# A change to a kernel

A Trainium2 kernel in raw Bass. Each change is traced through the code before it is run; then its result is given, and at the end why.

## The inputs

From the reference program:

~~~python
kernel_name = 'mk_vit_tower_postln_d2_tok_img1024_r4_d89858'
~~~

The reference program's inputs, by name, type and shape:

~~~text
x: float32 [16, 96, 96, 3]
L0_tok_W_proj: float32 [256, 768]
L0_tok_b_proj: float32 [256]
L0_tok_pos_emb: float32 [36, 256]
L0_attn_Wk: float32 [256, 256]
L0_attn_Wq: float32 [256, 256]
L0_attn_Wv: float32 [256, 256]
L0_attn_Wu: float32 [256, 256]
L0_attn_kln_w: float32 [16]
L0_attn_kln_b: float32 [16]
L0_attn_qln_w: float32 [16]
L0_attn_qln_b: float32 [16]
L0_ffn_cn_w1: float32 [256, 256]
L0_ffn_cn_b1: float32 [256]
L0_ffn_cn_w2: float32 [256, 128]
L0_ffn_cn_b2: float32 [128]
L0_ffn_cn_w3: float32 [128, 64]
L0_ffn_cn_b3: float32 [64]
L0_ffn_cn_w4: float32 [64, 1]
L0_ffn_cn_b4: float32 [1]
L0_ffn_gc_w1: float32 [256, 128]
L0_ffn_gc_b1: float32 [128]
L0_ffn_gc_w2: float32 [128, 64]
L0_ffn_gc_b2: float32 [64]
L0_ffn_gc_w3: float32 [64, 1]
L0_ffn_gc_b3: float32 [1]
L0_ffn_adaptive_range: float32 [1]
L1_attn_Wq: float32 [256, 256]
L1_attn_bq: float32 [256]
L1_attn_Wk: float32 [256, 256]
L1_attn_bk: float32 [256]
L1_attn_Wv: float32 [256, 256]
L1_attn_bv: float32 [256]
L1_attn_Wo: float32 [256, 256]
L1_attn_bo: float32 [256]
L1_ffn_Wr: float32 [256, 64]
L1_ffn_br: float32 [64]
L1_ffn_Wup: float32 [64, 256, 64]
L1_ffn_bup: float32 [64, 64]
L1_ffn_Wgate: float32 [64, 256, 64]
L1_ffn_bgate: float32 [64, 64]
L1_ffn_Wdown: float32 [64, 64, 256]
L1_ffn_bdown: float32 [64, 256]
~~~

## The kernel

This version passes the check below. Parts that the changes do not touch are left out, as marked.

~~~python
from contextlib import ExitStack
import numpy as np
import concourse.bass as bass
from concourse import mybir
F32 = mybir.dt.float32
F32R = mybir.dt.float32r
ALU = mybir.AluOpType
ACT = mybir.ActivationFunctionType
AX = mybir.AxisListType
P = 128
B, SEQ, E = 16, 36, 256
NT = B * SEQ
HALF = NT // 2
EC = E // P
KD = 768 // P
HEADS, HD = 16, 16
HPC = P // HD
QP = 64
QT = NT // 4
POOL_HEADS = (2,0)
DVE_HEADS = 5
PAIRS = B // 2
TRI = 3
NTRI = 6
TT, TTN = 96, 6
NX, XH = 64, 64
XP = NX // 2
GROUP = 64
NG = NT // GROUP
NGH = (NG + 1) // 2
BUDGET = NG * 16
EPS = 1e-5
NEG = -1e30
CYCLES = 3
WU = 2 * XP
WS = 4
HS = 4
HEAD = 1
LAG = 2
AHEAD = 3
TURN = {"scores": 6, "shift": 40, "sums": 48, "groups": 51, "selected": 65, "counts": 74, "total": 98}
FB = 3
FP = 2
CST = {}
# ... lines 45 to 47 left out
    def put(name, a):
        nonlocal at
        full = np.zeros((P, a.shape[1]), np.float32)
        full[:a.shape[0]] = a
        CST[name] = (at, a.shape[1])
        parts.append(full)
        at += a.shape[1]
# ... lines 55 to 75 left out
    half = HD // 2
# ... lines 77 to 82 left out
CONST = _constants()
PAR = ["kln_w", "kln_b", "qln_w", "qln_b", "b_proj", "b_proj1", "cn_b1", "cn_b11", "cn_b2", "cn_b3", "cn_b4",
       "gc_b1", "gc_b2", "gc_b3", "ar", "bq", "bq1", "bk", "bk1", "bv", "bv1", "bo", "bo1"]
PCOL = {n: i for i, n in enumerate(PAR)}
NPAR = len(PAR)
SHUFFLE = [p - 8 if p % 16 >= 8 else p + 8 for p in range(32)]
def build(nc, d, out):
    ctx = ExitStack()
    with ctx:
        def sb(name, shape, dt=F32):
            return ctx.enter_context(nc.sbuf_tensor(name, shape, dt))
        def sem(name):
            return ctx.enter_context(nc.semaphore(name))
        ps = ctx.enter_context(nc.psum_tensor("ps", [P, 8, 512], F32))
# ... lines 97 to 105 left out
        w_in = into[:, 4 * EC * E:].rearrange("p (u c n) -> p u c n", c=EC, n=P)
# ... lines 107 to 109 left out
        wr = sb("wr", [P, EC, NX])
# ... lines 111 to 114 left out
        wdown = sb("wdown", [P, XP, E])
        ha = sb("ha", [P, EC, NT])
# ... lines 117 to 120 left out
        kc = res
        def part(area, at, *shape, rows=P):
            n = int(np.prod(shape))
            flat = area[0:rows, at:at + n]
            if len(shape) == 1:
                return flat
            axes = "abcd"[:len(shape)]
            return flat.rearrange(f"p ({' '.join(axes)}) -> p {' '.join(axes)}",
                                  **{x: k for x, k in zip(axes[1:], shape[1:])})
# ... lines 130 to 132 left out
        kb = part(big, 0, EC, HPC, NT)
# ... lines 134 to 138 left out
        scal = sb("scal", [P, 2, HPC])
# ... lines 140 to 161 left out
        lg = part(tmp, 0, TTN, NX, rows=TT)
# ... lines 163 to 192 left out
        fs_dram = nc.dram_tensor("fs_dram", (NX, NT), F32, kind="Internal").ap()
# ... lines 194 to 199 left out
        before = xc[:].rearrange("p c n -> p (c n)")[:, 0:2 * NT - NX]
        parts = nc.alloc_sbuf_tensor_at("parts", [P, 2 * EC * NT + WS * 2 * E], F32R, offset=big_at + 4 * 2 * nk * HALF)
        x_hi = parts[:, 0:EC * NT].rearrange("p (c n) -> p c n", c=EC)
        x_lo = parts[:, EC * NT:2 * EC * NT].rearrange("p (c n) -> p c n", c=EC)
        w_parts = parts[:, 2 * EC * NT:].rearrange("p (s part n) -> p s part n", s=WS, part=2)
# ... lines 205 to 209 left out
        def C(name, rows=P):
            a, n = CST[name]
            return cst[0:rows, a:a + n]
        def par_col(name, rows=P):
            return par[0:rows, PCOL[name]:PCOL[name] + 1]
# ... lines 215 to 225 left out
        s_ld_in = sem("s_ld_in")
        s_ld_down = sem("s_ld_down")
# ... lines 228 to 246 left out
        s_kb2_ready = sem("s_kb2_ready")
# ... lines 248 to 250 left out
        s_khat_ready = sem("s_khat_ready")
# ... lines 252 to 254 left out
        s_scal_ready = sem("s_scal_ready")
# ... lines 256 to 274 left out
        s_var_psum = sem("s_var_psum")
        s_sdn_ready = sem("s_sdn_ready")
        s_x_ready = sem("s_x_ready")
# ... lines 278 to 295 left out
        s_lg_psum = sem("s_lg_psum")
# ... lines 297 to 316 left out
        s_ug_psum = sem("s_ug_psum")
        s_ug_ready = sem("s_ug_ready")
        s_hh_ready = sem("s_hh_ready")
        s_xhi_ready = sem("s_xhi_ready")
        s_xlo_ready = sem("s_xlo_ready")
        s_whi_ready = sem("s_whi_ready")
        s_wlo_ready = sem("s_wlo_ready")
# ... lines 324 to 326 left out
        s_y_psum = sem("s_y_psum")
# ... lines 328 to 338 left out
        def hs_(half):
            return slice(half * HALF, (half + 1) * HALF)
        def split(ap):
            return ap.rearrange("p (b t) -> p b t", t=SEQ)
        @block.sync
        def _(sp):
# ... lines 345 to 361 left out
            sp.dma_start(into[:, 4 * EC * E:], d["w_in"]).then_inc(s_ld_in, 16)
            sp.dma_start(wdown[:], d["wdown"]).then_inc(s_ld_down, 16)
            sp.wait_ge(s_u_psum, 2)
            sp.dma_start(wa1[:], d["wa1"]).then_inc(s_ld_a1, 16)
# ... lines 366 to 377 left out
            for i in range(TTN):
                sp.wait_ge(s_out_ready, i + 1)
                sp.dma_start(out[i * TT:(i + 1) * TT, :], ofin[:, i, :]).then_inc(s_stored, 16)
            sp.wait_ge(s_stored, 16 * TTN)
        cw1 = cw[:, 0:2 * E].rearrange("p (c n) -> p c n", c=EC)
        cw2 = cw[:, 2 * E:2 * E + 2 * P].rearrange("p (c n) -> p c n", c=EC)
# ... lines 384 to 388 left out
        def layer_in(layer):
            return ha if layer == 0 else hb
        def outputs_of(i):
            if i == PAIRS:
                return ((PAIRS - 2, 3 * P), (PAIRS - 1, 0))
            return ((i - 2, 3 * P),) if i >= 2 else ()
        def values_of(layer):
            return hb if layer == 0 else ha
        def pass_io(cy):
            return [(hb, res), (res, xc), (xc, res)][cy]
        @block.tensor
        def _(pe):
            def proj(w, x, bank, half_first=True):
                for half in range(2):
                    for c in range(EC):
                        for k in range(EC):
                            ins = pe.matmul(ps[:, bank + 2 * c + half, 0:HALF], w[:, k, c * P:(c + 1) * P],
                                            x[:, k, hs_(half)], start=(k == 0), stop=(k == EC - 1))
                return ins
# ... lines 408 to 424 left out
            def mean(n, half):
                pe.wait_ge(s_r_ready, 2 * n + half + 1)
                for c in range(EC):
                    ins = pe.matmul(ps[:, 6 + half, 0:HALF], C("all_mean"), res[:, c, hs_(half)],
                                    start=(c == 0), stop=(c == EC - 1))
                ins.then_inc(s_mean_psum, 1)
            def variance(n, half):
                pe.wait_ge(s_sqn_ready, 2 * n + half + 1)
                for c in range(EC):
                    ins = pe.matmul(ps[:, 3 * half, 0:HALF], C("all_mean"), sq[:, c, hs_(half)],
                                    start=(c == 0), stop=(c == EC - 1))
                ins.then_inc(s_var_psum, 1)
            def attention(layer):
                x = layer_in(layer)
                w = wa0 if layer == 0 else wa1
                def project_values(half):
                    if layer == 0:
                        pe.wait_ge(s_ld_a0v, 16)
                        pe.wait_ge(s_khat_ready if half else s_kcopy, 2 if half else 1)
                    else:
                        pe.wait_ge(s_qb_ready, 2 * half + 2)
                    for c in range(EC):
                        for k in range(EC):
                            ins = pe.matmul(ps[:, 2 + c if layer == 0 else 4 + half + 2 * c, 0:HALF],
                                            w[:, 2, k, c * P:(c + 1) * P], x[:, k, hs_(half)],
                                            start=(k == 0), stop=(k == EC - 1))
                    ins.then_inc(s_vt_psum, 1)
                def back(m):
                    pe.wait_ge(s_hrs_ready, m + 1)
                    pe.wait_ge(s_vt_ready, 1)
                    for t in (0, 2, 1, 3):
                        if t == 1:
                            pe.wait_ge(s_back_first, 2 * m + 2)
                        for c in range(EC):
                            ins = pe.matmul(ps[:, 4 * m + 2 * (t // 2) + c, (t % 2) * QT:(t % 2 + 1) * QT],
                                            C("head_back")[32 * t:32 * t + 32, c * P:(c + 1) * P],
                                            hrs[32 * t:32 * t + 32, m], start=True, stop=True)
                        ins.then_inc(s_back_psum if t % 2 else s_back_first, 1)
# ... lines 463 to 484 left out
                else:
                    pe.wait_ge(s_ld_a1, 16)
                    for half in range(2):
                        pe.wait_ge(s_x_ready, 3 + half)
                        for m, psum in ((1, s_k1_psum), (0, s_q1_psum)):
                            for c in range(EC):
                                for k in range(EC):
                                    ins = pe.matmul(ps[:, 4 * (1 - m) + 2 * c + half, 0:HALF],
                                                    wa1[:, m, k, c * P:(c + 1) * P], x[:, k, hs_(half)],
                                                    start=(k == 0), stop=(k == EC - 1))
                            ins.then_inc(psum, 1)
                    for half in range(2):
                        project_values(half)
                def scores(n, i):
                    if i == PAIRS // 2 - 1:
                        pe.wait_ge(s_q_ready, 2 * layer + 2)
                    if i == PAIRS // 2:
                        pe.wait_ge(s_kb2_ready, 2 + layer)
                    if i == 1 and layer == 0:
                        pe.wait_ge(s_vt_ready, 2)
                    if i >= 2:
                        pe.wait_ge(s_s_read if layer == 0 else s_sub_ready, n - 1)
                    for j in range(2):
                        b = 2 * i + j
                        for c in range(EC):
                            ins = pe.matmul(ps[QP * j:QP * j + QP, 2 * (i % 2) + c, 0:HPC * SEQ],
                                            qt[:, c, b * SEQ:b * SEQ + QP], kb[:, c, :, b * SEQ:(b + 1) * SEQ],
                                            start=True, stop=True)
                    ins.then_inc(s_s_psum, 1)
                def values(n, i):
                    if i == 0:
                        pe.wait_ge(s_qhat_ready if layer == 0 else s_qb_ready, 2 + 2 * layer)
                    if n:
                        pe.wait_ge(s_vm_ready, n)
                    for j in range(2):
                        pe.wait_ge(s_xr_ready, 2 * n + j + 1)
                        for c in range(EC):
                            ins = pe.transpose(ps[0:TRI * SEQ, 6, j * E + c * P:j * E + c * P + P], xr[:, j, c, :], ident)
                    ins.then_inc(s_v_psum, 1)
# ... lines 524 to 541 left out
                def weigh(n):
                    pe.wait_ge(s_pt_ready, n + 1)
                    pe.wait_ge(s_vm_ready, n + 1)
                    if n:
                        pe.wait_ge(s_o_ready, n)
                    for j in range(2):
                        for t in range(NTRI):
                            a, b_ = TRI * HD * t, min(TRI * HD * (t + 1), E)
                            ins = pe.matmul(ps[QP * j:QP * j + QP, 7, a:b_], pt[:, n % 2, t, QP * j:QP * j + QP],
                                            vm[:, n % 2, j, a:b_], start=True, stop=True)
                    ins.then_inc(s_o_psum, 1)
                def project_out(half):
                    for c in range(EC):
                        for k in range(EC):
                            ins = pe.matmul(ps[:, 2 * half + c, 0:HALF], w[:, 3, k, c * P:(c + 1) * P],
                                            cx[:, k, hs_(half)], start=(k == 0), stop=(k == EC - 1))
                    ins.then_inc(s_u_psum, 1)
# ... lines 559 to 583 left out
            def global_net(layer):
                if layer == 1:
                    pe.wait_ge(s_ld_gc, 16)
                    pe.wait_ge(s_gsum_ready, 1)
                    pe.wait_ge(s_l1r, 1)
                    for k in range(EC):
                        ins = pe.matmul(ps[:, 1, 320:320 + B], gw1[:, k, :], gsum[:, k, :],
                                        start=(k == 0), stop=(k == EC - 1))
                    ins.then_inc(s_g1p, 1)
                elif layer == 2:
                    pe.wait_ge(s_g1r, 1)
                    pe.matmul(ps[0:64, 1, 336:336 + B], gw2, gg1[:], start=True, stop=True).then_inc(s_g2p, 1)
                else:
                    pe.wait_ge(s_g2r, 1)
                    pe.matmul(ps[:, 1, 352:352 + B], gw3, gg2[:], start=True, stop=True).then_inc(s_g3p, 1)
            pe.wait_ge(s_ld_cn, 16)
            for cy in range(CYCLES):
                xin, _ = pass_io(cy)
                for half in range(2):
                    u = 2 * cy + half
                    if cy == 0:
                        pe.wait_ge(s_x_ready, half + 1)
                    else:
                        pe.wait_ge(s_f_ready, u - 1)
# ... lines 608 to 637 left out
            def route(step):
                if step == "scores":
                    pe.wait_ge(s_sc_ready, 1)
                    for i in range(TTN // 2):
                        ins = pe.transpose(ps[:, 3, i * TT:(i + 1) * TT],
                                           sc[:, i, :, :].rearrange("p h e -> p (h e)"), ident[0:TT, 0:TT])
                    ins.then_inc(s_tr_psum, 1)
                elif step == "shift":
                    pe.wait_ge(s_srt_ready, 1)
                    pe.matmul(ps[0:NX, 2, 0:HALF], ident[:, NX:P], srt[:], start=True, stop=True).then_inc(s_sh_psum, 1)
                elif step == "sums":
                    pe.wait_ge(s_st_ready, 1)
                    pe.matmul(ps[:, 1, 0:2 * NG], both, st[:], start=True, stop=True).then_inc(s_st_psum, 1)
                elif step == "groups":
                    pe.wait_ge(s_dg_ready, 1)
                    for j, bank in enumerate((0, 2)):
                        pe.matmul(ps[:, bank, 0:HALF], C("ones", NX),
                                  dg[:].rearrange("p g e -> p (g e)")[:, hs_(j)], start=True, stop=True)\
                          .then_inc(s_g_psum, 1)
                elif step == "selected":
                    pe.wait_ge(s_d_ready, 2)
                    pe.matmul(ps[:, 1, 0:NG], C("same_expert"), sel[:], start=True, stop=True).then_inc(s_d_psum, 1)
                elif step == "counts":
                    pe.wait_ge(s_cnt_ready, nk)
                    pe.matmul(ps[0:NX, 2, 0:nk], C("same_expert")[:, 0:NX], cnt[:, 0:nk], start=True, stop=True)
                    pe.matmul(ps[NX:P, 2, 0:nk], C("same_expert")[:, NX:P], cnt[:, 0:nk], start=True, stop=False)
                    pe.matmul(ps[NX:P, 2, 0:nk], ident[0:NX, 0:NX], cnt[0:NX, nk:2 * nk], start=False, stop=True)\
                      .then_inc(s_cnt_psum, 1)
                elif step == "total":
                    pe.wait_ge(s_mk_ready, 1)
                    pe.matmul(ps[:, 3, 0:HALF], C("same_half"), msc[:], start=True, stop=True).then_inc(s_sum_psum, 1)
            pe.wait_ge(s_ld_wr, 32)
            pe.wait_ge(s_x_ready, 6)
            for i in range(TTN):
                for k in range(EC):
                    ins = pe.matmul(ps[0:TT, 3, i * NX:(i + 1) * NX], ha[:, k, i * TT:(i + 1) * TT], wr[:, k, :],
                                    start=(k == 0), stop=(k == EC - 1))
            ins.then_inc(s_lg_psum, 1)
            pe.wait_ge(s_xhi_ready, 1)
            pe.wait_ge(s_xlo_ready, 1)
            for u in range(WU):
                pe.wait_ge(s_whi_ready, u + 1)
                pe.wait_ge(s_wlo_ready, u + 1)
                if u >= 2:
                    pe.wait_ge(s_ug_ready, u - 1)
                for half in range(2):
                    for step, at in TURN.items():
                        if at == 2 * u + half:
                            route(step)
                    for k in range(EC):
                        for w_part, x_part in ((0, x_hi), (0, x_lo), (1, x_hi)):
                            ins = pe.matmul(ps[:, 4 + 2 * (u % 2) + half, 0:HALF],
                                            w_parts[:, u % WS, w_part, k * P:(k + 1) * P], x_part[:, k, hs_(half)],
                                            start=(k == 0 and w_part == 0 and x_part is x_hi),
                                            stop=(k == EC - 1 and w_part == 1))
                ins.then_inc(s_ug_psum, 1)
            for step, at in TURN.items():
                if at >= 2 * WU:
                    route(step)
            pe.wait_ge(s_fs_ready, 1)
            for p in range(XP):
                pe.wait_ge(s_whi_ready, WU + p + 1)
                pe.wait_ge(s_wlo_ready, WU + p + 1)
                pe.wait_ge(s_hhi_ready, p + 1)
                pe.wait_ge(s_hlo_ready, p + 1)
                for half in range(2):
                    for c in range(EC):
                        for w_part, h_part in ((0, 0), (0, 1), (1, 0)):
                            ins = pe.matmul(ps[:, 2 * c + half, 0:HALF],
                                            w_parts[:, (WU + p) % WS, w_part, c * P:(c + 1) * P],
                                            h_parts[:, p % HS, h_part, hs_(half)],
                                            start=(p == 0 and w_part == 0 and h_part == 0), stop=False)
                ins.then_inc(s_y_psum, 1)
            pe.wait_ge(s_ld_misc, 48)
            for half in range(2):
                for c in range(EC):
                    ins = pe.matmul(ps[:, 2 * c + half, 0:HALF], bdown[NX * half:NX * half + NX, c * P:(c + 1) * P],
                                    fst[NX * half:NX * half + NX, :], start=False, stop=True)
            ins.then_inc(s_y_psum, 1)
            pe.wait_ge(s_y_ready, 1)
            for i in range(TTN):
# ... lines 719 to 724 left out
        def _(act):
            act.preload_act_table(ACT.Sqrt)
            act.memzero(qt[:, :, NT:NT + QP]).then_inc(s_act_n, 1)
            for m in range(2):
                act.wait_ge(s_w_psum, m + 1)
                act.activation(wkc[:, m].rearrange("p c n -> p (c n)"), ps[:, 4 + m, :], ACT.Copy)\
                   .then_inc(s_w_ready, 1)
            def bank4(first, half=None):
                return ps[:, first:first + 4, 0:HALF].rearrange("p (c h) n -> p c h n", c=EC)
            def halves(x):
                return x[:, :, 0:NT].rearrange("p c (h n) -> p c h n", h=2)
            def square(n, half):
                act.wait_ge(s_xc_ready, 2 * n + half + 1)
                act.activation(sq[:, :, hs_(half)], xc[:, :, hs_(half)], ACT.Square).then_inc(s_sqn_ready, 1)
            def deviation(n, half):
                act.wait_ge(s_var_psum, 2 * n + half + 1)
                act.activation(sd[:, 0, hs_(half)], ps[:, 3 * half, 0:HALF], ACT.Sqrt, bias=C("eps"))\
                   .then_inc(s_sdn_ready, 1)
            def attention(layer):
                def spread_keys(half, first, last):
                    for h in range(first, last):
                        for c in range(EC):
                            if layer == 0:
                                ins = act.activation(kb[:, c, h, hs_(half)], kc[:, c, hs_(half)], ACT.Identity,
                                                     bias=scal[:, 1, h:h + 1], scale=scal[:, 0, h:h + 1])
                            else:
                                ins = act.activation(kb[:, c, h, hs_(half)], kc[:, c, hs_(half)], ACT.Copy,
                                                     scale=C("head_of")[:, h:h + 1])
                    return ins
                if layer == 0:
                    act.wait_ge(s_ld_par, 16)
                    act.wait_ge(s_ld_cst, 16)
                    act.wait_ge(s_kcopy, 1)
                    act.activation(sq, kc[:], ACT.Square).then_inc(s_sq_k, 1)
                    act.wait_ge(s_kcopy, 2)
                    act.activation(sd, cx[:], ACT.Square).then_inc(s_sq_q, 1)
                    for m, psum in enumerate((s_kvar, s_qvar)):
                        act.wait_ge(psum, 1)
                        act.activation(hsd[:, m], ps[:, 4 * m, 0:QT], ACT.Sqrt, bias=C("eps")).then_inc(s_hsd_ready, 1)
                    act.wait_ge(s_scal_ready, 1)
                    act.wait_ge(s_khat_ready, 1)
                    spread_keys(0, DVE_HEADS, HPC).then_inc(s_kb_ready, 1)
                    for half in range(2):
                        act.wait_ge(s_qhat_ready, half + 1)
                        act.activation(qt[:, :, hs_(half)], cx[:, :, hs_(half)], ACT.Identity, bias=par_col("qln_b"),
                                       scale=par_col("qln_w")).then_inc(s_q_ready, 1)
                else:
                    for half in range(2):
                        for m, (psum, bias, buf) in enumerate(((s_k1_psum, "bk", kc), (s_q1_psum, "bq", cx))):
# ... lines 774 to 777 left out
                            ins.then_inc(s_qb_ready, 1)
                    act.wait_ge(s_khat_ready, 3)
                    spread_keys(0, DVE_HEADS, HPC).then_inc(s_kb_ready, 1)
                n0 = PAIRS * layer
                def exps(n):
                    act.wait_ge(s_sub_ready, n + 1)
                    if n >= 2:
                        act.wait_ge(s_turn_psum, n - 1 + layer)
                        act.wait_ge(s_rs_done, n - 1)
                    act.activation(psb[:, n % 2, 0:HEADS, :], ssb[:, n % 2], ACT.Exp, scale=0.25)\
                       .then_inc(s_p_ready, 1)
# ... lines 789 to 807 left out
                def keep_values(n):
                    act.wait_ge(s_v_psum, n + 1)
                    if n >= 2:
                        act.wait_ge(s_o_psum, n - 1)
                    act.activation(vm[:, n % 2].rearrange("p j e -> p (j e)"), ps[0:TRI * SEQ, 6, :], ACT.Copy)\
                       .then_inc(s_vm_ready, 1)
                for i in range(PAIRS + 2):
                    if i >= 1:
                        keep_turned(i - 1)
                    if i == layer:
                        act.wait_ge(s_khat_ready, 2 * layer + 2)
                    if layer <= i < 3:
                        mine = HPC - POOL_HEADS[layer]
                        steps = 3 - layer
                        ins = spread_keys(1, mine * (i - layer) // steps, mine * (i - layer + 1) // steps)
                        if i == 2:
                            ins.then_inc(s_kb2_ready, 1)
                    if i < PAIRS:
                        exps(n0 + i)
                        keep_values(n0 + i)
                act.preload_act_table(ACT.Sqrt)
                for half in range(2):
                    square(2 * layer, half)
                    deviation(2 * layer, half)
            attention(0)
            def global_net(layer):
                if layer == 1:
                    act.wait_ge(s_g1p, 1)
                    act.activation(gg1[:], ps[:, 1, 320:320 + B], ACT.Gelu, bias=par_col("gc_b1"), scale=1.0 / SEQ)\
                       .then_inc(s_g1r, 1)
                elif layer == 2:
                    act.wait_ge(s_g2p, 1)
                    act.activation(gg2[:], ps[0:64, 1, 336:336 + B], ACT.Gelu, bias=par_col("gc_b2", 64))\
                       .then_inc(s_g2r, 1)
                else:
                    act.wait_ge(s_g3p, 1)
                    act.wait_ge(s_pool_ready, 1)
                    act.activation(gth[:], ps[:, 1, 352:352 + B], ACT.Tanh, bias=gco[:, 1:2], scale=0.5)\
                       .then_inc(s_g3r, 1)
# ... lines 847 to 866 left out
                    act.wait_ge(s_l4p, 2 * cy + half + 1)
                    act.activation(th[:, hs_(half)], ps[:, 4 * half, 0:HALF], ACT.Tanh, bias=gco[:, 0:1], scale=0.5)\
                       .then_inc(s_th_ready, 1)
            act.preload_act_table(ACT.Sqrt)
            for half in range(2):
                square(1, half)
            for half in range(2):
                deviation(1, half)
            attention(1)
            act.wait_ge(s_x_ready, 6)
            act.activation(x_hi, ha[:], ACT.Copy).then_inc(s_xhi_ready, 1)
            def split_weights(u):
                if u >= WS:
                    if u - WS < WU:
                        act.wait_ge(s_ug_psum, u - WS + 1)
                    else:
                        act.wait_ge(s_y_psum, u - WS - WU + 1)
                w_ = w_in[:, u].rearrange("p c n -> p (c n)") if u < WU else wdown[:, u - WU]
                act.activation(w_parts[:, u % WS, 0], w_, ACT.Copy).then_inc(s_whi_ready, 1)
            act.wait_ge(s_ld_in, 16)
            act.wait_ge(s_ld_down, 16)
            act.wait_ge(s_ld_misc, 48)
            for u in range(AHEAD):
                split_weights(u)
            act.wait_ge(s_lg_sub, 1)
            act.activation(sc[:].rearrange("p i h e -> p h i e"), lg[:].rearrange("p (h i) e -> p h i e", h=2),
                           ACT.Exp).then_inc(s_lg_exp, 1)
            def split_hidden(p):
                act.wait_ge(s_hw_ready, p + 1)
                if p >= HS:
                    act.wait_ge(s_y_psum, p - HS + 1)
                act.activation(h_parts[:, p % HS, 0], hw[p % 3], ACT.Copy).then_inc(s_hhi_ready, 1)
            for u in range(WU):
                split_weights(u + AHEAD)
                p = u // 2
                if u == WU - 2:
                    for q in range(HEAD):
                        split_hidden(q)
                act.wait_ge(s_ug_psum, u + 1)
                if p >= 2:
                    act.wait_ge(s_hh_ready, p - 1)
# ... lines 908 to 919 left out
            act.preload_act_table(ACT.Sqrt)
            act.wait_ge(s_ag_ready, TTN)
            act.activation(sdf[:], ag[:, :, 1], ACT.Sqrt, bias=C("eps", TT)).then_inc(s_sdn_ready, 1)
        @block.gpsimd
        def _(pool):
            for j in range(2):
                pool.memset(psb[:, j, HEADS:NTRI * TRI, :], 0.0).then_inc(s_pool_n, 1)
            pool.wait_ge(s_ld_cst, 16)
            for layer in range(2):
                vt = values_of(layer)
                for i in range(PAIRS):
                    if i == 1 and POOL_HEADS[layer]:
                        pool.wait_ge(s_khat_ready, 2 * layer + 2)
                        pool.wait_ge(s_scal_ready, 1)
                        for h in range(HPC - POOL_HEADS[layer], HPC):
                            for c in range(EC):
                                ins = pool.tensor_scalar(kb[:, c, h, hs_(1)], kc[:, c, hs_(1)], scal[:, 0, h:h + 1],
                                                         scal[:, 1, h:h + 1], ALU.mult, ALU.add)
                        ins.then_inc(s_kb2_ready, 1)
                    if layer and i == 1:
                        def blocks(x, half):
                            return x[:, :, hs_(half)].rearrange("p c (b t) -> p c b t", t=SEQ)
                        cosb = C("cos").unsqueeze(1).unsqueeze(1).to_broadcast([P, EC, B // 2, SEQ])
                        sinb = C("sin").unsqueeze(1).unsqueeze(1).to_broadcast([P, EC, B // 2, SEQ])
                        pool.wait_ge(s_qswap_ready, 1)
                        pool.tensor_tensor(blocks(xc, 0), blocks(xc, 0), sinb, ALU.mult).then_inc(s_rope_n, 1)
                        pool.tensor_tensor(blocks(cx, 1), blocks(cx, 1), cosb, ALU.mult).then_inc(s_rope_n, 1)
                        pool.wait_ge(s_rope_n, 2)
                        pool.tensor_tensor(qt[:, :, hs_(1)], cx[:, :, hs_(1)], xc[:, :, hs_(0)], ALU.add)\
                            .then_inc(s_q_ready, 1)
                    if layer or i:
                        pool.wait_ge(s_v_psum, PAIRS * layer + i)
                    pool.wait_ge(s_vt_ready, 2 * layer + 1 + i // (PAIRS // 2))
                    for j in range(2):
                        b = 2 * i + j
                        rep = vt[:, :, b * SEQ:(b + 1) * SEQ].unsqueeze(2).to_broadcast([P, EC, TRI, SEQ])
                        own = C("v_mask").rearrange("p (k r) -> p k r", r=TRI).unsqueeze(3).to_broadcast([P, EC, TRI, SEQ])
                        pool.tensor_tensor(xr[:, j].rearrange("p k (r t) -> p k r t", r=TRI), rep, own, ALU.mult)\
                            .then_inc(s_xr_ready, 1)
            pool.wait_ge(s_ld_cst, 16)
            pool.wait_ge(s_x_ready, 6)
            pool.memset(sel[:], 0.0).then_inc(s_pool_n, 1)
            for i, (rows, first) in enumerate(((slice(0, NX), 0), (slice(NX, P), NG - NGH))):
                at = NT - NX + NX * first
                pool.wait_ge(s_pool_n, 3 + 3 * i)
                pool.memset(before[rows, 0:at], 1.0).then_inc(s_pool_n, 1)
                pool.tensor_copy(before[rows, at:at + NX], C("before")[rows, :]).then_inc(s_pool_n, 1)
                pool.memset(before[rows, at + NX:2 * NT - NX], 0.0).then_inc(s_pool_n, 1)
            pool.wait_ge(s_pool_n, 9)
            def split_weights(u):
                pool.wait_ge(s_whi_ready, u + 1)
                w_ = w_in[:, u].rearrange("p c n -> p (c n)") if u < WU else wdown[:, u - WU]
                pool.tensor_tensor(w_parts[:, u % WS, 1], w_, w_parts[:, u % WS, 0].bitcast(F32), ALU.subtract)\
                    .then_inc(s_wlo_ready, 1)
            for u in range(AHEAD):
                split_weights(u)
            for u in range(WU):
                split_weights(u + AHEAD)
                if u % 2:
                    p = u // 2
                    pool.wait_ge(s_ug_ready, u + 1)
                    pool.tensor_tensor(hh[:, p], uu[:, p % 2], vv[:, p % 2], ALU.mult).then_inc(s_hh_ready, 1)
            for p in range(XP - AHEAD):
                split_weights(WU + p + AHEAD)
        @block.vector
        def _(v):
            marked = [0]
            def mark(ins):
                marked[0] += 1
                return ins.then_inc(s_dve_n, 1)
            def chain(ins):
                mark(ins)
                v.wait_ge(s_dve_n, marked[0])
# ... lines 993 to 995 left out
            chain(v.tensor_scalar(gco[:, 0:1], par_col("cn_b4"), 0.5, None, ALU.mult))
            v.tensor_scalar(gco[:, 1:2], par_col("gc_b3"), 0.5, None, ALU.mult).then_inc(s_pool_ready, 1)
            for c in range(EC):
                mark(v.tensor_scalar(posb[:, c], posb[:, c], par_col("b_proj1" if c else "b_proj"), None, ALU.add))
# ... lines 1000 to 1006 left out
            def halves(x):
                return x[:, :, 0:NT].rearrange("p c (h n) -> p c h n", h=2)
            def center(n, half):
                v.wait_ge(s_mean_psum, 2 * n + half + 1)
                v.wait_ge(s_r_ready, 2 * n + half + 1)
                v.tensor_tensor(xc[:, :, hs_(half)], res[:, :, hs_(half)],
                                ps[:, 6 + half, 0:HALF].unsqueeze(1).to_broadcast([P, EC, HALF]), ALU.subtract)\
                 .then_inc(s_xc_ready, 1)
            def rescale(n, half, dst):
                v.wait_ge(s_sdn_ready, 2 * n + half + 1)
                chain(v.reciprocal(rs[:, 0, hs_(half)], sd[:, 0, hs_(half)]))
                v.wait_ge(s_xc_ready, 2 * n + half + 1)
                v.tensor_tensor(dst[:, :, hs_(half)], xc[:, :, hs_(half)],
                                rs[:, 0, hs_(half)].unsqueeze(1).to_broadcast([P, EC, HALF]), ALU.mult)\
                 .then_inc(s_x_ready, 1)
            def attention(layer):
                def keep_values_t(half):
                    v.wait_ge(s_vt_psum, 2 * layer + half + 1)
                    for c in range(EC):
                        ins = v.tensor_copy(values_of(layer)[:, c, hs_(half)],
                                            ps[:, 2 + c if layer == 0 else 4 + half + 2 * c, 0:HALF])
                    ins.then_inc(s_vt_ready, 1)
                if layer == 0:
                    v.wait_ge(s_ld_cst, 16)
                    for j, col in enumerate(("kln_w", "kln_b")):
                        ins = v.tensor_scalar(scal[:, j], C("head_of"), par_col(col), None, ALU.mult)
                    ins.then_inc(s_scal_ready, 1)
                    v.wait_ge(s_kraw, 1)
                    for c in range(EC):
# ... lines 1036 to 1049 left out
                    for m, (x_, done) in enumerate(((kc, s_khat_ready), (cx, s_qhat_ready))):
# ... lines 1051 to 1054 left out
                        if m == 0:
                            v.wait_ge(s_scal_ready, 1)
                            v.wait_ge(s_khat_ready, 1)
                            for h in range(DVE_HEADS):
                                for c in range(EC):
# ... lines 1060 to 1062 left out
                    def second_half():
                        keep_values_t(1)
                else:
                    cosb = C("cos").unsqueeze(1).unsqueeze(1).to_broadcast([P, EC, B // 2, SEQ])
                    sinb = C("sin").unsqueeze(1).unsqueeze(1).to_broadcast([P, EC, B // 2, SEQ])
                    def blocks(x, half):
                        return x[:, :, hs_(half)].rearrange("p c (b t) -> p c b t", t=SEQ)
# ... lines 1070 to 1080 left out
                    v.tensor_tensor(kc[:, :, hs_(0)], kc[:, :, hs_(0)], xc[:, :, hs_(0)], ALU.add)\
                     .then_inc(s_khat_ready, 1)
                    v.wait_ge(s_dve_n, marked[0])
                    v.tensor_tensor(qt[:, :, hs_(0)], cx[:, :, hs_(0)], sq[:, :, hs_(0)], ALU.add)\
                     .then_inc(s_q_ready, 1)
                    keep_values_t(0)
                    v.wait_ge(s_khat_ready, 3)
                    v.wait_ge(s_qb_ready, 4)
                    v.stream_shuffle(xc[:, :, hs_(0)], cx[:, :, hs_(1)], SHUFFLE).then_inc(s_qswap_ready, 1)
# ... lines 1090 to 1094 left out
                    def second_half():
                        v.wait_ge(s_qb_ready, 4)
                        mark(v.stream_shuffle(xc[:, :, hs_(1)], kc[:, :, hs_(1)], SHUFFLE))
                        v.wait_ge(s_dve_n, marked[0])
                        mark(v.tensor_tensor(blocks(xc, 1), blocks(xc, 1), sinb, ALU.mult))
                        chain(v.tensor_tensor(blocks(kc, 1), blocks(kc, 1), cosb, ALU.mult))
                        v.tensor_tensor(kc[:, :, hs_(1)], kc[:, :, hs_(1)], xc[:, :, hs_(1)], ALU.add)\
                         .then_inc(s_khat_ready, 1)
                n0 = PAIRS * layer
                def spread(a):
                    return a.unsqueeze(2).to_broadcast([P, HEADS, SEQ])
                def shift(n, i):
# ... lines 1107 to 1118 left out
                    if layer == 0:
                        v.wait_ge(s_s_read, n + 1)
                        chain(v.tensor_reduce(mx[:, a], ssb[:, a], AX.X, ALU.max))
                        v.tensor_tensor(ssb[:, a], ssb[:, a], spread(mx[:, a]), ALU.subtract).then_inc(s_sub_ready, 1)
                    else:
                        v.wait_ge(s_dve_n, marked[0])
                        v.tensor_tensor(sh, pss, mv.unsqueeze(3).to_broadcast([P, EC, HPC, SEQ]), ALU.subtract)\
                         .then_inc(s_sub_ready, 1)
                def sums(n):
                    a = n % 2
                    v.wait_ge(s_p_ready, n + 1)
                    v.tensor_reduce(sm[:, a], psb[:, a, 0:HEADS, :], AX.X, ALU.add).then_inc(s_rs_done, 1)
                    v.wait_ge(s_rs_done, n + 1)
                    chain(v.reciprocal(rc[:, a], sm[:, a]))
                def keep_weighed(n):
                    a = n % 2
                    v.wait_ge(s_o_psum, n + 1)
                    if n >= 2:
                        v.wait_ge(s_turn_psum, n + layer + 1)
                    v.tensor_tensor(osb[:, a].rearrange("p (h d) -> p h d", d=HD),
                                    ps[:, 7, 0:E].rearrange("p (h d) -> p h d", d=HD),
                                    rc[:, a].unsqueeze(2).to_broadcast([P, HEADS, HD]), ALU.mult)\
                     .then_inc(s_o_ready, 1)
                def residual(half):
                    x = layer_in(layer)
                    v.wait_ge(s_u_psum, 2 * layer + half + 1)
                    for c in range(EC):
                        if layer == 0:
                            ins = v.tensor_tensor(res[:, c, hs_(half)], ps[:, 2 * half + c, 0:HALF], x[:, c, hs_(half)],
                                                  ALU.add)
                        else:
                            ins = v.scalar_tensor_tensor(res[:, c, hs_(half)], ps[:, 2 * half + c, 0:HALF],
                                                         par_col("bo1" if c else "bo"), x[:, c, hs_(half)],
                                                         ALU.add, ALU.add)
                    ins.then_inc(s_r_ready, 1)
# ... lines 1154 to 1174 left out
            attention(0)
            v.wait_ge(s_x_ready, 2)
            for c in range(EC):
                ins = v.tensor_reduce(gsum[:, c], split(hb[:, c, :]), AX.X, ALU.add)
# ... lines 1179 to 1197 left out
                    ins.then_inc(s_f_ready, 1)
                    if cy == CYCLES - 1:
                        v.wait_ge(s_f_ready, u + 1)
                        v.tensor_tensor(res[:, :, t_], res[:, :, t_], hb[:, :, t_], ALU.add).then_inc(s_r_ready, 1)
            for half in range(2):
                center(1, half)
            for half in range(2):
                rescale(1, half, hb)
            attention(1)
            v.wait_ge(s_xhi_ready, 1)
            v.tensor_tensor(x_lo, ha[:], x_hi.bitcast(F32), ALU.subtract).then_inc(s_xlo_ready, 1)
            v.wait_ge(s_lg_psum, 1)
            v.wait_ge(s_ld_wr, 32)
            chain(v.tensor_tensor(lg[:], ps[0:TT, 3, 0:TTN * NX].rearrange("p (i e) -> p i e", e=NX),
                                  br[:].unsqueeze(1).to_broadcast([TT, TTN, NX]), ALU.add))
            chain(v.tensor_reduce(lm[:], lg[:], AX.X, ALU.max))
            v.tensor_tensor(lg[:], lg[:], lm[:].unsqueeze(2).to_broadcast([TT, TTN, NX]), ALU.subtract)\
             .then_inc(s_lg_sub, 1)
            v.wait_ge(s_lg_exp, 1)
            chain(v.tensor_reduce(ls[:].rearrange("p (i h) -> p i h", h=2), sc[:], AX.X, ALU.add))
            chain(v.reciprocal(lr[:], ls[:]))
            flat = sc[:].rearrange("p i h e -> p (i h) e")
            v.tensor_tensor(flat, flat, lr[:].unsqueeze(2).to_broadcast([TT, TTN, NX]), ALU.mult)\
# ... lines 1221 to 1297 left out
            chain(v.tensor_tensor(rank[:, 0:NGH], rank[:, 0:NGH], rank[:, NGH:2 * NGH], ALU.add))
            v.tensor_scalar(sel[0:NX, 0:NGH], rank[0:NX, 0:NGH], float(BUDGET), None, ALU.is_lt).then_inc(s_d_ready, 1)
            v.tensor_scalar(sel[NX:P, NGH:NG], rank[NX:P, 2 * NGH - NG:NGH], float(BUDGET), None, ALU.is_lt)\
             .then_inc(s_d_ready, 1)
# ... lines 1302 to 1337 left out
            for p in range(XP + LAG):
# ... lines 1339 to 1344 left out
                if p >= LAG:
                    q = p - LAG
                    v.wait_ge(s_hhi_ready, q + 1)
                    v.tensor_tensor(h_parts[:, q % HS, 1], hw[q % 3], h_parts[:, q % HS, 0].bitcast(F32), ALU.subtract)\
                     .then_inc(s_hlo_ready, 1)
            v.wait_ge(s_y_psum, XP + 1)
            for c in range(EC):
                ins = v.tensor_tensor(res[:, c].rearrange("p (h n) -> p h n", h=2), ps[:, 2 * c:2 * c + 2, 0:HALF],
# ... lines 1353 to 1363 left out
def _layout(a):
    def chunks(w):
        return np.ascontiguousarray(w.reshape(-1, P, w.shape[1]).transpose(1, 0, 2))
    x = a["x"].reshape(B, 6, 16, 6, 16, 3).transpose(2, 4, 5, 0, 1, 3).reshape(768, NT)
    cols = {
        "kln_w": np.tile(a["L0_attn_kln_w"], HPC), "kln_b": np.tile(a["L0_attn_kln_b"], HPC),
        "qln_w": np.tile(a["L0_attn_qln_w"], HPC), "qln_b": np.tile(a["L0_attn_qln_b"], HPC),
        "b_proj": a["L0_tok_b_proj"], "cn_b1": a["L0_ffn_cn_b1"], "cn_b2": a["L0_ffn_cn_b2"],
        "cn_b3": a["L0_ffn_cn_b3"], "cn_b4": np.tile(a["L0_ffn_cn_b4"], P), "gc_b1": a["L0_ffn_gc_b1"],
        "gc_b2": a["L0_ffn_gc_b2"], "gc_b3": np.tile(a["L0_ffn_gc_b3"], P), "ar": np.tile(a["L0_ffn_adaptive_range"], P),
# ... lines 1374 to 1380 left out
    def top(w, rows=P):
        full = np.zeros((rows, w.shape[1]), np.float32)
        full[:w.shape[0]] = w
        return full
    cw = np.concatenate([chunks(a["L0_ffn_cn_w1"]).reshape(P, -1), chunks(a["L0_ffn_cn_w2"]).reshape(P, -1),
                         a["L0_ffn_cn_w3"], top(np.tile(a["L0_ffn_cn_w4"], (1, P)))], axis=1)
    gw = np.concatenate([chunks(a["L0_ffn_gc_w1"]).reshape(P, -1), a["L0_ffn_gc_w2"],
                         top(np.tile(a["L0_ffn_gc_w3"], (1, P)))], axis=1)
    def experts_in(w):
        return w.reshape(XP, 2, EC, P, XH).transpose(3, 0, 2, 1, 4).reshape(P, XP, E)
    return {
# ... lines 1392 to 1396 left out
        "cw": cw, "gw": gw, "wr": chunks(a["L1_ffn_Wr"]), "br": np.tile(a["L1_ffn_br"][None, :], (TT, 1)),
        "bdown": np.tile(a["L1_ffn_bdown"], (2, 1)), "bup": a["L1_ffn_bup"].reshape(XP, P).T,
# ... lines 1399 to 1402 left out
def kernel(**inputs):
    import concourse.bacc as _bacc
    from concourse.bass_utils import run_bass_kernel_spmd as _run
    arrays = {k: np.ascontiguousarray(v) for k, v in _layout({k: np.asarray(v) for k, v in inputs.items()}).items()}
    nc = _bacc.Bacc("TRN2", target_bir_lowering=False, num_devices=1)
    d = {k: nc.dram_tensor(k + "_in", v.shape, F32, kind="ExternalInput").ap() for k, v in arrays.items()}
    out = nc.dram_tensor("out", (NT, E), F32, kind="ExternalOutput").ap()
    build(nc, d, out)
    r = _run(nc, [{k + "_in": v for k, v in arrays.items()}], core_ids=[0])
    return r.results[0]["out"].reshape(B, SEQ, E)
~~~

## The check

Each version is built for the chip and then run in the instruction-level simulator with its race detector on. The run must end, and the outputs must be finite and agree with the reference within bounds. A version can fail by a data race, a semaphore race, a deadlock, NaN or inf, wrong values, a read of memory that it has not written, or a refusal by the build. The simulator fills memory that was never written with NaN and refuses most reads of bytes that still belong to an earlier tile.

## Change 1, to the kernel above

~~~diff
--- before.py
+++ after.py
@@ -17,7 +17,7 @@
 HPC = P // HD
 QP = 64
 QT = NT // 4
-POOL_HEADS = (2,0)
+POOL_HEADS = (3, 2)
 DVE_HEADS = 5
 PAIRS = B // 2
 TRI = 3
@@ -499,7 +499,7 @@
                     if i == PAIRS // 2 - 1:
                         pe.wait_ge(s_q_ready, 2 * layer + 2)
                     if i == PAIRS // 2:
-                        pe.wait_ge(s_kb2_ready, 2 + layer)
+                        pe.wait_ge(s_kb2_ready, 2 + 2 * layer)
                     if i == 1 and layer == 0:
                         pe.wait_ge(s_vt_ready, 2)
                     if i >= 2:
@@ -666,21 +666,26 @@
                 elif step == "total":
                     pe.wait_ge(s_mk_ready, 1)
                     pe.matmul(ps[:, 3, 0:HALF], C("same_half"), msc[:], start=True, stop=True).then_inc(s_sum_psum, 1)
+            def logits(half):
+                pe.wait_ge(s_x_ready, 5 + half)
+                for i in range(half * TTN // 2, (half + 1) * TTN // 2):
+                    for k in range(EC):
+                        ins = pe.matmul(ps[0:TT, 2, i * NX:(i + 1) * NX], ha[:, k, i * TT:(i + 1) * TT], wr[:, k, :],
+                                        start=(k == 0), stop=(k == EC - 1))
+                ins.then_inc(s_lg_psum, 1)
             pe.wait_ge(s_ld_wr, 32)
-            pe.wait_ge(s_x_ready, 6)
-            for i in range(TTN):
-                for k in range(EC):
-                    ins = pe.matmul(ps[0:TT, 3, i * NX:(i + 1) * NX], ha[:, k, i * TT:(i + 1) * TT], wr[:, k, :],
-                                    start=(k == 0), stop=(k == EC - 1))
-            ins.then_inc(s_lg_psum, 1)
-            pe.wait_ge(s_xhi_ready, 1)
-            pe.wait_ge(s_xlo_ready, 1)
+            logits(0)
             for u in range(WU):
                 pe.wait_ge(s_whi_ready, u + 1)
                 pe.wait_ge(s_wlo_ready, u + 1)
                 if u >= 2:
                     pe.wait_ge(s_ug_ready, u - 1)
                 for half in range(2):
+                    if u == 0:
+                        if half:
+                            logits(1)
+                        pe.wait_ge(s_xhi_ready, half + 1)
+                        pe.wait_ge(s_xlo_ready, half + 1)
                     for step, at in TURN.items():
                         if at == 2 * u + half:
                             route(step)
@@ -740,6 +745,14 @@
                 act.wait_ge(s_var_psum, 2 * n + half + 1)
                 act.activation(sd[:, 0, hs_(half)], ps[:, 3 * half, 0:HALF], ACT.Sqrt, bias=C("eps"))\
                    .then_inc(s_sdn_ready, 1)
+            def split_weights(u):
+                if u >= WS:
+                    if u - WS < WU:
+                        act.wait_ge(s_ug_psum, u - WS + 1)
+                    else:
+                        act.wait_ge(s_y_psum, u - WS - WU + 1)
+                w_ = w_in[:, u].rearrange("p c n -> p (c n)") if u < WU else wdown[:, u - WU]
+                act.activation(w_parts[:, u % WS, 0], w_, ACT.Copy).then_inc(s_whi_ready, 1)
             def attention(layer):
                 def spread_keys(half, first, last):
                     for h in range(first, last):
@@ -828,6 +841,11 @@
                 act.preload_act_table(ACT.Sqrt)
                 for half in range(2):
                     square(2 * layer, half)
+                    if layer == 1 and half == 0:
+                        act.wait_ge(s_ld_in, 16)
+                        act.wait_ge(s_ld_down, 16)
+                        for u in range(AHEAD):
+                            split_weights(u)
                     deviation(2 * layer, half)
             attention(0)
             def global_net(layer):
@@ -873,21 +891,10 @@
             for half in range(2):
                 deviation(1, half)
             attention(1)
-            act.wait_ge(s_x_ready, 6)
-            act.activation(x_hi, ha[:], ACT.Copy).then_inc(s_xhi_ready, 1)
-            def split_weights(u):
-                if u >= WS:
-                    if u - WS < WU:
-                        act.wait_ge(s_ug_psum, u - WS + 1)
-                    else:
-                        act.wait_ge(s_y_psum, u - WS - WU + 1)
-                w_ = w_in[:, u].rearrange("p c n -> p (c n)") if u < WU else wdown[:, u - WU]
-                act.activation(w_parts[:, u % WS, 0], w_, ACT.Copy).then_inc(s_whi_ready, 1)
-            act.wait_ge(s_ld_in, 16)
-            act.wait_ge(s_ld_down, 16)
+            for half in range(2):
+                act.wait_ge(s_x_ready, 5 + half)
+                act.activation(x_hi[:, :, hs_(half)], ha[:, :, hs_(half)], ACT.Copy).then_inc(s_xhi_ready, 1)
             act.wait_ge(s_ld_misc, 48)
-            for u in range(AHEAD):
-                split_weights(u)
             act.wait_ge(s_lg_sub, 1)
             act.activation(sc[:].rearrange("p i h e -> p h i e"), lg[:].rearrange("p (h i) e -> p h i e", h=2),
                            ACT.Exp).then_inc(s_lg_exp, 1)
@@ -928,14 +935,6 @@
             for layer in range(2):
                 vt = values_of(layer)
                 for i in range(PAIRS):
-                    if i == 1 and POOL_HEADS[layer]:
-                        pool.wait_ge(s_khat_ready, 2 * layer + 2)
-                        pool.wait_ge(s_scal_ready, 1)
-                        for h in range(HPC - POOL_HEADS[layer], HPC):
-                            for c in range(EC):
-                                ins = pool.tensor_scalar(kb[:, c, h, hs_(1)], kc[:, c, hs_(1)], scal[:, 0, h:h + 1],
-                                                         scal[:, 1, h:h + 1], ALU.mult, ALU.add)
-                        ins.then_inc(s_kb2_ready, 1)
                     if layer and i == 1:
                         def blocks(x, half):
                             return x[:, :, hs_(half)].rearrange("p c (b t) -> p c b t", t=SEQ)
@@ -947,6 +946,17 @@
                         pool.wait_ge(s_rope_n, 2)
                         pool.tensor_tensor(qt[:, :, hs_(1)], cx[:, :, hs_(1)], xc[:, :, hs_(0)], ALU.add)\
                             .then_inc(s_q_ready, 1)
+                    if i == 1 + layer and POOL_HEADS[layer]:
+                        pool.wait_ge(s_khat_ready, 2 * layer + 2)
+                        for h in range(HPC - POOL_HEADS[layer], HPC):
+                            for c in range(EC):
+                                if layer == 0:
+                                    ins = pool.tensor_scalar(kb[:, c, h, hs_(1)], kc[:, c, hs_(1)], scal[:, 0, h:h + 1],
+                                                             scal[:, 1, h:h + 1], ALU.mult, ALU.add)
+                                else:
+                                    ins = pool.tensor_scalar(kb[:, c, h, hs_(1)], kc[:, c, hs_(1)],
+                                                             C("head_of")[:, h:h + 1], None, ALU.mult)
+                        ins.then_inc(s_kb2_ready, 1)
                     if layer or i:
                         pool.wait_ge(s_v_psum, PAIRS * layer + i)
                     pool.wait_ge(s_vt_ready, 2 * layer + 1 + i // (PAIRS // 2))
@@ -957,6 +967,16 @@
                         pool.tensor_tensor(xr[:, j].rearrange("p k (r t) -> p k r t", r=TRI), rep, own, ALU.mult)\
                             .then_inc(s_xr_ready, 1)
             pool.wait_ge(s_ld_cst, 16)
+            def split_weights(u):
+                pool.wait_ge(s_whi_ready, u + 1)
+                w_ = w_in[:, u].rearrange("p c n -> p (c n)") if u < WU else wdown[:, u - WU]
+                pool.tensor_tensor(w_parts[:, u % WS, 1], w_, w_parts[:, u % WS, 0].bitcast(F32), ALU.subtract)\
+                    .then_inc(s_wlo_ready, 1)
+            for u in range(AHEAD):
+                split_weights(u)
+            pool.wait_ge(s_xhi_ready, 1)
+            pool.tensor_tensor(x_lo[:, :, hs_(0)], ha[:, :, hs_(0)], x_hi[:, :, hs_(0)].bitcast(F32), ALU.subtract)\
+                .then_inc(s_xlo_ready, 1)
             pool.wait_ge(s_x_ready, 6)
             pool.memset(sel[:], 0.0).then_inc(s_pool_n, 1)
             for i, (rows, first) in enumerate(((slice(0, NX), 0), (slice(NX, P), NG - NGH))):
@@ -966,13 +986,6 @@
                 pool.tensor_copy(before[rows, at:at + NX], C("before")[rows, :]).then_inc(s_pool_n, 1)
                 pool.memset(before[rows, at + NX:2 * NT - NX], 0.0).then_inc(s_pool_n, 1)
             pool.wait_ge(s_pool_n, 9)
-            def split_weights(u):
-                pool.wait_ge(s_whi_ready, u + 1)
-                w_ = w_in[:, u].rearrange("p c n -> p (c n)") if u < WU else wdown[:, u - WU]
-                pool.tensor_tensor(w_parts[:, u % WS, 1], w_, w_parts[:, u % WS, 0].bitcast(F32), ALU.subtract)\
-                    .then_inc(s_wlo_ready, 1)
-            for u in range(AHEAD):
-                split_weights(u)
             for u in range(WU):
                 split_weights(u + AHEAD)
                 if u % 2:
@@ -1204,11 +1217,13 @@
             for half in range(2):
                 rescale(1, half, hb)
             attention(1)
-            v.wait_ge(s_xhi_ready, 1)
-            v.tensor_tensor(x_lo, ha[:], x_hi.bitcast(F32), ALU.subtract).then_inc(s_xlo_ready, 1)
-            v.wait_ge(s_lg_psum, 1)
+            v.wait_ge(s_xhi_ready, 2)
+            v.wait_ge(s_xlo_ready, 1)
+            v.tensor_tensor(x_lo[:, :, hs_(1)], ha[:, :, hs_(1)], x_hi[:, :, hs_(1)].bitcast(F32), ALU.subtract)\
+             .then_inc(s_xlo_ready, 1)
+            v.wait_ge(s_lg_psum, 2)
             v.wait_ge(s_ld_wr, 32)
-            chain(v.tensor_tensor(lg[:], ps[0:TT, 3, 0:TTN * NX].rearrange("p (i e) -> p i e", e=NX),
+            chain(v.tensor_tensor(lg[:], ps[0:TT, 2, 0:TTN * NX].rearrange("p (i e) -> p i e", e=NX),
                                   br[:].unsqueeze(1).to_broadcast([TT, TTN, NX]), ALU.add))
             chain(v.tensor_reduce(lm[:], lg[:], AX.X, ALU.max))
             v.tensor_tensor(lg[:], lg[:], lm[:].unsqueeze(2).to_broadcast([TT, TTN, NX]), ALU.subtract)\
~~~

### Trace

1. Diff, hunk by hunk.
- `POOL_HEADS` goes from `(2,0)` to `(3, 2)`: the split of `kb` second-half heads between ACT and Pool.
- PE `scores`: the `s_kb2_ready` target becomes `2 + 2 * layer`.
- PE: `logits(half)` replaces the loop over six tiles; bank 3 becomes bank 2; `s_x_ready` 5 then 6; `s_lg_psum` now reaches 2; per-half waits on `s_xhi_ready` and `s_xlo_ready`.
- ACT: `split_weights` is defined earlier and called for u = 0..2 inside `attention(1)`, after `square(2, 0)`, writing `w_parts` slots 0..2.
- ACT: `x_hi` is written in two halves.
- Pool: the key block moves after the rope block, at `i == 1 + layer`, loses the `s_scal_ready` wait and gains a layer-1 form.
- Pool: `split_weights` moves ahead of the `s_x_ready` 6 wait; Pool writes `x_lo` half 0.
- DVE: writes `x_lo` half 1, waits `s_lg_psum` 2, reads bank 2.

2. Head coverage. HPC = 128 // 16 = 8. Layer 0: `mine` = 5 over 3 steps, so ACT takes 0..1, 1..3, 3..5; Pool takes 5, 6, 7. Layer 1: `mine` = 6 over 2 steps, so ACT takes 0..3 at i=1 and 3..6 at i=2; Pool takes 6, 7. All eight are covered once.

3. Counts of `s_kb2_ready`. Layer 0 adds one from ACT at i=2 and one from Pool, total 2. Layer 1 adds one from each, total 4. The targets are 2 and 4. Each is the full sum at that point, so no subset of increments meets it early; layer-1 increments come far later than the layer-0 wait. No ambiguity.

4. Is `scal` still written before Pool reads it without `pool.wait_ge(s_scal_ready, 1)`? DVE writes `scal` ahead of `v.wait_ge(s_kraw, 1)`, and the `s_khat_ready` increments of layer 0 come later on DVE. Pool waits `s_khat_ready` 2. The Trainium skill calls the VectorE queue strict FIFO, with the next op held by the pipeline flush; its warning concerns a same-engine read with no semaphore, whereas Pool's read here sits behind a semaphore from a much later DVE op. `scal` has landed.

5. Layer-1 Pool form: `tensor_scalar` on SBUF operands, scalar `C("head_of")[:, h:h + 1]`, a [P, 1] column of `cst`, after `pool.wait_ge(s_ld_cst, 16)`. ACT uses the same column as its scale. No PSUM operand, so the PSUM rule does not bar it from Pool. It reads `kc` half 1 after `s_khat_ready` 4, whose fourth increment is on the `kc` add in `second_half`.
Since `kc = res`, does `residual(1)` overwrite it early? That needs `s_u_psum` 4, hence attention output of the second half, hence scores at i=4, which wait `s_kb2_ready` 4. Ordered.

6. Can Pool's wait at layer-1 i=2 form a cycle? ACT already waits `s_khat_ready` 4 at i=1, before `exps(n0 + 1)` and `keep_values(n0 + 1)`. Pool's xr for pair 2 feeds `values(n0 + 2)`, which waits `s_vm_ready` n0+2, an ACT step after that wait. So the fourth khat increment cannot depend on Pool's pair 2. ACT's own i=2 increment already follows `keep_values(n0 + 1)`, so values for the first two pairs precede scores i=4, and Pool needs only the first of them. No cycle.

7. Logits tiles. Half 0: i = 0..2, tokens 0..287; half 1: i = 3..5, tokens 288..575. HALF = 288, so each matches one rescale. `s_x_ready` is incremented by DVE twice for n = 0, 1, 2: 5 is half 0 of the last norm, 6 half 1.

8. Bank 2. Earlier tenants: `project_out(1)` writes banks 2 and 3, read by `residual(1)`. Mean and variance for half 1 use 7 and 3; `variance` waits `s_sqn_ready` 6, which needs center, mean and `s_r_ready`. Their call lines are left out, but x_ready 6 needs them and they precede this part on PE. So bank 2 is free when PE reaches `logits(0)`. `deviation(2, 1)` may still read bank 3, a different bank, which explains the move. Later tenants "shift" and "groups" hang on DVE results after lg is read; "scores" in bank 3 waits `s_sc_ready`. DVE reads bank 2 only at `s_lg_psum` 2. Each tile's accumulation stops before the next start in the bank, so cleared bits harm no open group.

9. First units. u=0 half 0 writes bank 4 after `s_xhi_ready` 1, which ACT posts after `attention(1)`; half 1 writes bank 5 after both halves are split. u=1 writes banks 6 and 7, whose `center` reads precede `square`. Old readers are past.

10. `s_xlo_ready` has two writers. Pool posts the first; DVE has `v.wait_ge(s_xlo_ready, 1)` before its own. The order is forced: value 1 means half 0, value 2 both. `s_whi_ready` and `s_wlo_ready` keep one writer each, in order u=0,1,2,3,....

11. Early `w_parts` writes. `parts` overlays `big`, whose printed tenant is `kb`. ACT reaches `square(2, 0)` after its whole pair loop, including `exps(15)`, which waits `s_sub_ready` 16; that is DVE after the last scores matmuls, so all `kb` reads are complete. Pool follows `s_whi_ready`.
Could `sq`, `sd` or `rs` lie under slots 0..2 or `x_lo`? Their definitions, `nk` and the other `big` tenants are in left-out lines; this stays open. One sign: in layer 1, DVE reads `sq` for `qt` after posting khat 3 while ACT fills `kb`, so `sq` sits outside live `kb`.
Sources: `into` and `wdown` are guarded by `s_ld_in` and `s_ld_down`, whose DMAs precede the SP wait on `s_u_psum` 2.

12. Deadlock around the new tail. ACT splits weights with DMA waits only (u < 4), then deviation, then x_hi. Pool needs whi 1..3, then xhi 1. DVE needs xhi 2 and xlo 1. PE `logits(1)` needs whi 1, wlo 1, xhi 1, xlo 1 and x_ready 6, but not xlo 2 or lg_sub. ACT's `s_lg_sub` wait follows from `s_lg_psum` 2. No loop closes.

13. Pool's `before` writes into `xc` still follow `s_x_ready` 6, and `s_pool_n` gains no increment, so targets 3, 6 and 9 stand.

14. Forecast: counts, banks and ordering close on the printed lines. The riskiest new access is the early `w_parts` write over `big`, closed for `kb` by `act.wait_ge(s_sub_ready, n + 1)` at n = 15; only unseen tenants could break it. A pass is expected.

Verdict before the run: it passes the check (chance of passing: 77 in 100).

### Result

The version passed the check.

## Why change 1 passed

A near version failed with a data race:

~~~text
PsumBankConflict: PSUM bank conflict (core 0): PE WRITE(ps) and the earlier Activation READ(ps) both use PSUM bank 3, partitions 0-31, and nothing orders them: the earlier instruction is Activation instruction #179 and engine PE is only synchronized with Activation instructions through #178.
Prior Instruction I-2931 : ACT Activation wait:S[s_var_psum]>=6 out=[dt.float32@tmp_set+1440:[[4224, 128], [1, 288]]] in=[dt.float32@ps_set+1536:[[4096, 128], [1, 288]], dt.float32@cst_set+1140:[[1277, 128], [1, 1]], 1, 0] func=ActivationFunctionType.Sqrt  update:S[s_sdn_ready]++1
[cut]
~~~

From that version to this one:

~~~diff
--- before.py
+++ after.py
@@ -671,5 +671,5 @@
                 for i in range(half * TTN // 2, (half + 1) * TTN // 2):
                     for k in range(EC):
-                        ins = pe.matmul(ps[0:TT, 3, i * NX:(i + 1) * NX], ha[:, k, i * TT:(i + 1) * TT], wr[:, k, :],
+                        ins = pe.matmul(ps[0:TT, 2, i * NX:(i + 1) * NX], ha[:, k, i * TT:(i + 1) * TT], wr[:, k, :],
                                         start=(k == 0), stop=(k == EC - 1))
                 ins.then_inc(s_lg_psum, 1)
@@ -1224,5 +1224,5 @@
             v.wait_ge(s_lg_psum, 2)
             v.wait_ge(s_ld_wr, 32)
-            chain(v.tensor_tensor(lg[:], ps[0:TT, 3, 0:TTN * NX].rearrange("p (i e) -> p i e", e=NX),
+            chain(v.tensor_tensor(lg[:], ps[0:TT, 2, 0:TTN * NX].rearrange("p (i e) -> p i e", e=NX),
                                   br[:].unsqueeze(1).to_broadcast([TT, TTN, NX]), ALU.add))
             chain(v.tensor_reduce(lm[:], lg[:], AX.X, ALU.max))
~~~

The easiest place to break is the new early write by `logits(0)`. The removed code waited `pe.wait_ge(s_x_ready, 6)`; `rescale(2, 1)` posts that value after waiting `s_sdn_ready` 6, so `deviation(2, 1)` had already read bank 3. `logits(0)` waits only for 5, which stands on `deviation(2, 0)`, a reader of bank 0.

The near version wrote the logits into bank 3. Its message names ACT's Sqrt, waiting `s_var_psum` >= 6 and reading `ps_set+1536`, which is 3 * 512. That is `deviation(2, 1)`, and nothing ordered PE behind it. The PE instruction is not named. Only the logits bank differs in the version that passed, and `logits(1)` waits `s_x_ready` 6, so it is a matmul of `logits(0)`.

The version here writes `ps[0:TT, 2, ...]`, and DVE reads bank 2 too. Bank 2 last held `project_out(1)`, read by `residual(1)`. PE waits `s_r_ready` 6 in `mean(2, 1)`. That call is not printed, but `logits(1)` needs `s_x_ready` 6, which needs it, and no such call is printed between `logits(0)` and `logits(1)`, so it stands before both on PE.

The deciding rule is in the message and the Trainium skill's PSUM page: two engines may not touch one bank and quadrant unordered. The skill reports wrong data and an error for such a collision; neither version has a chip run (not run).

The trace in hindsight. The forecast was right. Step 8 decided it: `deviation(2, 1)` may still read bank 3, "a different bank, which explains the move", and the near version's message confirms exactly that. 

Step 8 rests partly on left-out mean and variance calls, but derives their place from `s_x_ready` 6. Step 11 leaves the layout of `big` open, and its sign about `sq` is an inference: ACT fills only heads 5 to 7 of half 0 there, so it does not cover all of `kb`. The pass settles the overlay doubt for the simulator. The message also places `sd` in `tmp_set`, so `sd` is not under `w_parts` as long as `parts` stays inside `big`, whose size is not printed. Step 4's order partly rests on left-out DVE lines.

To carry over. When a wait is lowered so that half of a job starts early, list what the old count also ordered: here `s_x_ready` 6 covered ACT's last read of bank 3, and 5 does not. Then check the last reader of every PSUM bank the early half writes.
